# A change to a kernel

A Trainium2 kernel in raw Bass for eight cores. Each change is traced through the code before it is run; then its result is given, and at the end why.

## The inputs

From the reference program:

~~~python
kernel_name = 'mk_seq_postln_d2_jaxref_r8_f47f8d'
~~~

The reference program's inputs, by name, type and shape, before any split over the cores:

~~~text
L0_attn_x: float32 [4, 512, 256]
L0_attn_q_a_w: float32 [256, 192]
L0_attn_q_a_ln_w: float32 [192]
L0_attn_q_b_w: float32 [192, 3072]
L0_attn_kv_a_w: float32 [256, 128]
L0_attn_kv_a_ln_w: float32 [64]
L0_attn_kv_b_w: float32 [64, 4096]
L0_attn_o_w: float32 [2048, 256]
L0_ffn_gate_w: int32 [1024, 256]
L0_ffn_gate_scale: float32 [1024]
L0_ffn_up_w: int32 [1024, 256]
L0_ffn_up_scale: float32 [1024]
L0_ffn_down_w: int32 [256, 1024]
L0_ffn_down_scale: float32 [256]
L1_attn_w_qkv: float32 [256, 768]
L1_attn_w_out: float32 [256, 256]
L1_ffn_up_kernel: float32 [256, 1024]
L1_ffn_up_bias: float32 [1024]
L1_ffn_down_kernel: float32 [1024, 256]
L1_ffn_down_bias: float32 [256]
~~~

## The kernel

This version passes the check below. Parts that the changes do not touch are left out, as marked.

~~~python
from contextlib import ExitStack
import numpy as np
import concourse.bass as bass
from concourse import mybir
F32 = mybir.dt.float32
BF16 = mybir.dt.bfloat16
F32R = mybir.dt.float32r
U32 = mybir.dt.uint32
ALU = mybir.AluOpType
ACT = mybir.ActivationFunctionType
AX = mybir.AxisListType
P = 128
NCORES = 8
B, T, D = 4, 512, 256
SHARE = NCORES // B
TT = T // P
KD = D // P
H = 16
NP = H // 2
LN_EPS, RMS_EPS = 1e-5, 1e-6
NOPE, ROPE, VH, LAT, QL = 128, 64, 128, 64, 192
# ... lines 22 to 26 left out
QOFF = (0, P, 0, 0)
PT_ROW = (TT - 1) * P
# ... lines 29 to 35 left out
GH = H // GROUPS
I = 1024
KI = I // P
ZERO = 128.0
HD = D // H
OWN = P // SHARE
TO = T // SHARE
TOT = TO // P
HALF = T // 2
ROWS = 32
HG = P // ROWS
NG = H // HG
# ... lines 48 to 58 stand in the diff
BUFS = 4
LAG0, LAG1 = 3, 4
# ... lines 61 to 67 stand in the diff
C_SEL, C_SELPAD, C_DEN, C_SIGN, C_HALF = C_BF, C_BF + OWN, C_BF + OWN + 2 * P, C_BF + OWN + 3 * P, C_BF + OWN + 3 * P + 1
C_ALL = C_HALF + 1
V_GATE, V_UP, V_BIAS, V_LNQ, V_ALL = 0, KI, 2 * KI, 3 * KI, 3 * KI + 2
R_DOWN, R_BIAS, R_LNKV, R_ALL = 0, D, 2 * D, 2 * D + LAT
class Chain:
    def __init__(self, engine, sem):
        self.engine, self.sem, self.n = engine, sem, 0
# ... lines 75 to 79 left out
class Norm:
    def __init__(self, sem, stage):
# ... lines 82 to 86 left out
        self.ln_done = sem(stage + "_ln_done")
class Prep:
    def __init__(self, sem):
        self.consts_loaded = sem("consts_loaded")
        self.bf_ready = sem("bf_ready")
        self.warm = sem("warm")
        self.root_chain = sem("root_chain")
# ... lines 94 to 100 stand in the diff
        self.wk_loaded = sem("wk_loaded")
        self.wv_loaded = sem("wv_loaded")
# ... lines 103 to 113 left out
        self.l1w_loaded = sem("l1w_loaded")
# ... lines 115 to 124 left out
        self.fp4_step = [sem(f"fp4_step{m}") for m in range(2)]
        self.fp4_offsets = sem("fp4_offsets")
# ... lines 127 to 150 left out
        self.maxed = sem(stage + "_maxed")
        self.exped = sem(stage + "_exped")
        self.probs_T = sem(stage + "_probs_T")
        self.pT_copied = [sem(stage + f"_pT{i}_copied") for i in range(3)]
        self.pv_done = sem(stage + "_pv_done")
        self.inverted = sem(stage + "_inverted")
# ... lines 157 to 161 left out
        self.scaled = sem(stage + "_scaled")
# ... lines 163 to 171 left out
class Mha(Norm):
    def __init__(self, sem, stage):
        Norm.__init__(self, sem, stage)
        self.proj_out = sem(stage + "_proj_out")
# ... lines 176 to 198 stand in the diff
        self.ctx_kept = sem(stage + "_ctx_kept")
        self.sums_out = sem(stage + "_sums_out")
        self.inverted = sem(stage + "_inverted")
        self.sums_spread = sem(stage + "_sums_spread")
        self.ctx_ready = sem(stage + "_ctx_ready")
def build(nc, w, out):
    ctx = ExitStack()
    with ctx:
        def sb(name, shape, dt=F32):
            return ctx.enter_context(nc.sbuf_tensor(name, shape, dt))
        def sem(name):
# ... lines 210 to 220 stand in the diff
        warm_bf = res[:, 0, :].bitcast(BF16)
        bn6 = sb("bn6", [P, TT, 6])
        mv = sb("mv", [P, TT, 2])
        lnv = sb("lnv", [P, TT])
        rstd = sb("rstd", [P, TT])
        late = sb("late", [P, 2 * KD * I + 2 * KD * NG * P + KD * D + NG * D])
        ident, ident_bf = consts[:, C_IDENT:C_IDENT + P], consts_bf[:, C_IDENT:C_IDENT + P]
        causal_bf = consts_bf[:, C_CAUSAL:C_CAUSAL + P]
        ownrow_bf = consts_bf[:, C_OWNROW:C_OWNROW + 2 * P]
        owncol_bf = consts_bf[:, C_OWNCOL:C_OWNCOL + OWN]
# ... lines 231 to 237 stand in the diff
        lnkv = prows[:, R_LNKV:R_LNKV + LAT]
        eps_ln, eps_rms = eps[:, 0:1], eps[:, 1:2]
        arena = sb("arena", [P, 25988])
        arena_r = sb("arena_r", [P, 14336], F32R)
        def view(memory, at, dims):
            v = memory[:, at:at + int(np.prod(dims))]
            names = "abcd"[:len(dims)]
            if len(dims) == 1:
                return v
            return v.rearrange(f"p ({' '.join(names)}) -> p {' '.join(names)}", **dict(zip(names, dims)))
        class At:
            def __init__(self, memory, at=0):
                self.memory, self.at = memory, at
            def take(self, dims):
                v = view(self.memory, self.at, dims)
                self.at += int(np.prod(dims))
                assert self.at <= self.memory.shape[1], (self.at, dims)
                return v
# ... lines 256 to 262 stand in the diff
        assert H * QL <= 2 * n4 <= H * QL + GH * D
        a, r = At(arena), At(arena_r)
        w_hi, w_lo = r.take([NP, 2, 2, P]), r.take([NP, 2, P])
        qn_hi, qn_lo = r.take([2, T]), r.take([2, T])
        codes_at = r.at
# ... lines 268 to 272 left out
        a.at = pT_at.at
# ... lines 274 to 290 left out
        amax, steps4, floor4, unit4, back4 = (a.take([2, NB]) for _ in range(5))
# ... lines 292 to 295 left out
        q_at = r.at
        gate = f.take([BUFS, HALF])
        h_whole = f.take([BUFS, HALF])
        o = At(arena, fp4_at)
        offsets = [o.take([NB, BS]) for _ in range(2)]
# ... lines 301 to 314 stand in the diff
        ctx1 = f.take([NG, TO])
        ctx1n = f.take([NG, TO])
        inverse_rows = f.take([2, TOT * HG, ROWS])
        newton4 = f.take([4, TT])
        assert f.at <= fp4_at
        def w4_natural(m):
# ... lines 321 to 333 stand in the diff
            return bank[6 + i % 2][:, TO:TO + TOT * HG]
        def inverse_of(i):
            return bank[6 + i % 2][:, TO + TOT * HG:TO + 2 * TOT * HG]
# ... lines 337 to 345 stand in the diff
        m1, f1, m2, f2 = Mla(sem, "mla"), Ffn(sem, "ffn0"), Mha(sem, "mha"), Ffn(sem, "ffn1")
        stored = sem("stored")
        block = ctx.enter_context(nc.Block())
        @block.sync
        def _(sp):
            sp.dma_start(xT[:], w["xT"]).then_inc(g.xT_loaded, 16)
            sp.dma_start(wqa, w["wqa"]).then_inc(g.qa_loaded, 16)
            sp.dma_start(lnkv, w["prows"][:, R_LNKV:R_LNKV + LAT].broadcast_to([P, LAT])).then_inc(g.tables_loaded, 16)
# ... lines 354 to 369 left out
            for i in range(GROUPS):
                of = slice(GH * i, GH * i + GH)
                sp.dma_start(owT[:, of, :], w["owT"][:, of, :]).then_inc(g.ow_loaded[i], 16)
            sp.dma_start(consts[:, C_OWNROW:C_ALL], w["consts"][:, C_OWNROW:C_ALL]).then_inc(g.consts_rest, 16)
            sp.dma_start(prows[:, 0:R_LNKV], w["prows"][:, 0:R_LNKV].broadcast_to([P, R_LNKV])).then_inc(g.prows_loaded, 16)
            sp.dma_start(x_tok[:], w["x_tok"]).then_inc(g.x_loaded, 16)
            sp.wait_ge(g.folded, GROUPS)
            sp.dma_start(fp4[0], w["fp4_up"]).then_inc(g.fp4_loaded[0], 16)
# ... lines 378 to 384 stand in the diff
                sp.dma_start(out[:, t, :], x_tok[:, t, :]).then_inc(stored, 16)
            sp.wait_ge(stored, 16 * TOT)
        @block.gpsimd
# ... lines 388 to 394 stand in the diff
                m, part = divmod(part, CAST_PARTS)
                if part == 0:
                    pool.wait_ge(g.ints_loaded[m], 16)
                of = slice(part * KD * I // CAST_PARTS, (part + 1) * KD * I // CAST_PARTS)
                pool.tensor_scalar(codes[m][:, of], codes[m][:, of].bitcast(F32), -ZERO, None, ALU.add).then_inc(g.ints_cast, 1)
            for n in range(NP):
                for hh in range(2):
                    for q in range(TT):
                        pool.wait_ge(m1.inverted, 3 * (2 * n + hh) + (1, 1, 2, 3)[q])
# ... lines 404 to 406 left out
                    if n == hh == 0:
                        for m, name in enumerate(("gate_codes", "up_codes", "down_codes")):
                            pool.dma_start(codes[m], w[name]).then_inc(g.ints_loaded[m], 16)
# ... lines 410 to 415 stand in the diff
            root = Chain(pool, g.root_chain)
            def newton(z, half, tiles, nth):
                of = slice(half * tiles // 2, (half + 1) * tiles // 2)
# ... lines 419 to 422 left out
                for step in range(ROOT_STEPS):
# ... lines 424 to 428 left out
                    root.did(pool.tensor_scalar(t, t, 1.5, None, ALU.add))
                    root.wait()
                    if step < ROOT_STEPS - 1:
# ... lines 432 to 451 stand in the diff
                pool.tensor_scalar(fp4[m], fp4[m], FP4_MAX / 2, -FP4_MAX / 2, ALU.min, ALU.max).then_inc(g.fp4_step[m], 1)
            def fp4_scale(m):
                pool.wait_ge(g.fp4_step[m], 4)
                blocks = fp4[m].rearrange("p (n k) -> p n k", k=BS)
                pool.tensor_tensor(blocks, blocks, back4[:, m, :].unsqueeze(2).broadcast_to([P, NB, BS]), ALU.mult)\
# ... lines 457 to 465 stand in the diff
            for m in range(2):
                pool.wait_ge(g.fp4_rounded, BACK_PARTS * (m + 1))
                pool.tensor_copy(w4_natural(m), offsets[m].rearrange("p n k -> p (n k)")).then_inc(g.fp4_ready, 1)
        @block.tensor
        def _(pe):
            def transposed(z, source, half, ready):
                for t in (2 * half, 2 * half + 1):
                    pe.wait_ge(ready, t + 1)
                    for k in range(KD):
                        at = k * HALF + t % 2 * P
                        last = pe.transpose(bank[half][:, at:at + P], source[:, t, k * P:(k + 1) * P], ident)
                last.then_inc(z.xs_T, 1)
# ... lines 478 to 632 left out
            def ffn(z, halves, inputs, hidden, ups, downs, lag):
                steps = halves * KI
                for u in range(steps + lag):
# ... lines 636 to 638 left out
                    if u < steps:
# ... lines 640 to 644 left out
                        for m, weights in enumerate(ups):
                            to = bank[2 + u % BUFS][:, m * HALF:(m + 1) * HALF]
# ... lines 647 to 658 left out
                    for t in range(2):
                        for part in range(2):
                            to, first, end = (bank[6 + half], 0, 1) if halves == 2 else (bank[6 + t], t, t)
                            last = pe.matmul(to[:, t * D:(t + 1) * D],
                                             hidden[:, (u - lag) % BUFS, part, t * P:(t + 1) * P], downs[:, i, :],
                                             start=(i == part == 0 and t == first), stop=(i == KI - 1 and part == 1 and t == end))
                        if halves == 1 and i == KI - 1 and t == 0:
                            last.then_inc(z.h_used, 1)
                    last.then_inc(z.h_used, 1)
# ... lines 668 to 750 stand in the diff
                    last = pe.matmul(sums1_of(i)[:, t * HG:(t + 1) * HG], ctx1[:, i, t * P:(t + 1) * P], den_rows[:, ::ROWS],
                                     start=True, stop=True)
                last.then_inc(z.sums_out, 1)
            def spread(i):
                pe.wait_ge(z.inverted, 2 * i + 2)
                for t in range(TOT):
                    last = pe.matmul(spread1_of(i)[:, t * P:(t + 1) * P],
# ... lines 758 to 787 stand in the diff
                    for i in groups:
                        last = pe.matmul(bank[t][:, 0:D], ctx1n[:, i, t * P:(t + 1) * P], wo1[:, i, :],
# ... lines 790 to 798 stand in the diff
            projected((NG - 1,))
            keep_busy(BUSY[0])
            pe.wait_ge(m2.res_done, TOT)
            for t in range(TOT):
                pe.wait_ge(m2.ln_done, t + 1)
# ... lines 804 to 810 left out
        def _(act):
            act.dma_start(params[:], w["params"]).then_inc(g.params_loaded, 16)
            copy = lambda to, src, scale=1.0: act.activation(to, src, ACT.Copy, scale=scale)
            act.preload_act_table_set("natural_log_exp_and_others")
            def inverse_deviation(z, half, tiles, nth):
# ... lines 816 to 819 left out
                act.activation(rstd[:, of], lnv[:, of], ACT.Exp, scale=-0.5).then_inc(z.rstd_ready, 1)
# ... lines 821 to 823 left out
            for t in range(TT):
                act.wait_ge(z.qa_out, t + 1)
# ... lines 826 to 832 stand in the diff
            act.wait_ge(z.rms_log, 2)
            act.activation(rms, lnr, ACT.Exp, scale=-0.5).then_inc(z.rms_ready, 1)
# ... lines 835 to 900 left out
                        nope(n + 1, 1)
# ... lines 902 to 910 stand in the diff
                copy(inputs[0][:, :, half * HALF:(half + 1) * HALF], banked(half)).then_inc(z.xT_hi, 1)
            def high_hidden(z, u, hidden):
# ... lines 913 to 915 left out
                copy(hidden[:, u % BUFS, 0, :], h_whole[:, u % BUFS, :]).then_inc(z.h_hi, 1)
# ... lines 917 to 919 left out
            for u in range(2 * KI + 1):
                if u < 2 * KI:
                    act.wait_ge(z.h_in, u + 1)
                    act.activation(gate[:, u % BUFS, :], bank[2 + u % BUFS][:, 0:HALF], ACT.Silu,
                                   scale=params[:, V_GATE + u % KI:V_GATE + u % KI + 1]).then_inc(z.gated, 1)
# ... lines 925 to 929 left out
            z = m2
# ... lines 931 to 984 stand in the diff
            copy(ctx1[:, NG - 1, :], ctx1_of(NG - 1)).then_inc(z.ctx_kept, 1)
# ... lines 986 to 988 left out
            for t in range(TOT):
                act.wait_ge(z.xs_T, t + 1)
                copy(x_parts1[0][:, :, t * P:(t + 1) * P], bank[t][:, 0:D].rearrange("p (k c) -> p k c", k=KD)).then_inc(z.xT_hi, 1)
            act.preload_act_table_set("gelu_apprx_tanh_and_others")
            for u in range(KI + 1):
                if u < KI:
# ... lines 995 to 997 left out
                    act.activation(h_whole[:, u % BUFS, :], bank[2 + u % BUFS][:, 0:TO], ACT.Gelu_apprx_tanh,
                                   bias=params[:, V_BIAS + u:V_BIAS + u + 1]).then_inc(z.h_whole, 1)
# ... lines 1000 to 1005 left out
        def _(dve):
# ... lines 1007 to 1146 left out
            def fp4_back(part):
                m, part = divmod(part, BACK_PARTS)
                cols = slice(part * KD * I // BACK_PARTS, (part + 1) * KD * I // BACK_PARTS)
                dve.wait_ge(g.fp4_step[m], 5)
                dve.transpose(offsets[m].rearrange("p n k -> p (n k)")[:, cols], fp4[m][:, cols]).then_inc(g.fp4_rounded, 1)
# ... lines 1152 to 1251 left out
            sums(1)
            statistics(z, 1, TT)
# ... lines 1254 to 1317 stand in the diff
                dve.wait_ge(z.proj_out, t + 1)
                dve.tensor_tensor(res[:, t, :], bank[t][:, 0:D], x_own[:, t, :], ALU.add).then_inc(z.res_done, 1)
# ... lines 1320 to 1378 left out
    twice = np.concatenate([q_b, q_b[P:]], axis=0)
# ... lines 1380 to 1393 left out
    for name, at in (("wq1", 0), ("wk1", D)):
        heads = qkv[:, at:at + D].reshape(D, H, 1, HD)
        shared[name] = _tiled(np.concatenate([heads, heads], axis=2).reshape(D, H * ROWS))
    shared["wv1"] = _tiled(qkv[:, 2 * D:])
# ... lines 1398 to 1404 left out
    for core in range(NCORES):
        batch, share = divmod(core, SHARE)
        maps.append(dict(shared, x_tok=np.ascontiguousarray(_tiled(x[batch])), xT=np.ascontiguousarray(_tiled(x[batch].T)),
                         consts=_constants(share)))
# ... lines 1409 to 1416 left out
    for core in range(NCORES):
# ... lines 1418 to 1421 left out
~~~

## The check

Each version is built for the chip and then run in the instruction-level simulator with its race detector on. The run must end, and the outputs must be finite and agree with the reference within bounds. A version can fail by a data race, a semaphore race, a deadlock, NaN or inf, wrong values, a read of memory that it has not written, or a refusal by the build. The simulator fills memory that was never written with NaN and refuses most reads of bytes that still belong to an earlier tile.

## Change 1, to the kernel above

~~~diff
--- before.py
+++ after.py
@@ -48,11 +48,13 @@
 KEYS = tuple(2 * P * (t + 1) for t in range(TOT))
 SPAN = tuple(TO - OWN * j for j in range(TT))
 PT_BUFS = 2 * HG
+PAIRS1 = H // 2
 BS = 32
 AMAX_PARTS = 4
 BACK_PARTS = 4
-OFFSET_PARTS, PAUSE = 4, 2
-BACK_AT = (4, 5, 6, 7, 10, 11, 12, 13)
+OFFSET_PARTS = 4
+EARLY_ROUNDS, ROUND_PARTS = 2, 8
+BACKS = (0, 0, 1, 1, 1, 1, 1, 3)
 NB = 2048 // BS
 ROUND = 1.5 * 2.0 ** 22
 FP4_MAX = 6.0
@@ -61,7 +63,6 @@
 NEG = -3.0e38
 ROOT_GUESS, ROOT_STEPS = 1.835257e-20, 3
 CAST_PARTS = 8
-CLEAR_PARTS = 4
 CAST_FROM = 6
 WARM, BUSY = 10, (9, 2, 5)
 C_IDENT, C_CAUSAL, C_OWNROW, C_OWNCOL, C_BF = 0, P, 2 * P, 4 * P, 4 * P + OWN
@@ -94,7 +95,7 @@
         self.var_safe = sem("var_safe")
         self.guessed = sem("guessed")
         self.cleared = sem("cleared")
-        self.apart_cleared = sem("apart_cleared")
+        self.even_ready = sem("even_ready")
         self.xT_loaded = sem("xT_loaded")
         self.qa_loaded = sem("qa_loaded")
         self.params_loaded = sem("params_loaded")
@@ -176,23 +177,23 @@
         self.xs_T = sem(stage + "_xs_T")
         self.xT_ready = sem(stage + "_xT_ready")
         self.own_T = sem(stage + "_own_T")
+        self.own_T_first = sem(stage + "_own_T_first")
+        self.own_T_second = sem(stage + "_own_T_second")
         self.own_out = sem(stage + "_own_out")
-        self.ownT_d = sem(stage + "_ownT_d")
         self.own_kept = sem(stage + "_own_kept")
         self.q_out = sem(stage + "_q_out")
         self.k_out = sem(stage + "_k_out")
         self.v_out = sem(stage + "_v_out")
         self.q_first = sem(stage + "_q_first")
         self.q_ready = sem(stage + "_q_ready")
-        self.q_apart_d = sem(stage + "_q_apart_d")
-        self.q_apart_a = sem(stage + "_q_apart_a")
         self.k_first = sem(stage + "_k_first")
         self.k_ready = sem(stage + "_k_ready")
         self.v_ready = sem(stage + "_v_ready")
         self.rows_out = sem(stage + "_rows_out")
         self.maxed = sem(stage + "_maxed")
         self.exped = sem(stage + "_exped")
-        self.probs_T = sem(stage + "_probs_T")
+        self.first_T = sem(stage + "_first_T")
+        self.second_T = sem(stage + "_second_T")
         self.pT_first = sem(stage + "_pT_first")
         self.pT_second = sem(stage + "_pT_second")
         self.pv_done = sem(stage + "_pv_done")
@@ -210,11 +211,11 @@
             return ctx.enter_context(nc.semaphore(name))
         consts = sb("consts", [P, C_ALL])
         consts_bf = sb("consts_bf", [P, C_BF], BF16)
-        zeros_bf = sb("zeros_bf", [P, 2 * P], BF16)
         params = sb("params", [P, V_ALL])
         prows = sb("prows", [P, R_ALL])
         eps = sb("eps", [P, 2])
         lnq_s = sb("lnq_s", [P, 2])
+        even_scale = sb("even_scale", [P, 1])
         x_tok = sb("x_tok", [P, TT, D])
         xT = sb("xT", [P, KD, T])
         res = sb("res", [P, TT, D])
@@ -231,7 +232,7 @@
         sel = consts[:, C_SEL:C_SEL + OWN]
         selpad = consts[:, C_SELPAD:C_SELPAD + 2 * P].rearrange("p (a c) -> p a c", a=2)
         den_rows = consts[:, C_DEN:C_DEN + P]
-        sign, half_scale = consts[:, C_SIGN:C_SIGN + 1], consts[:, C_HALF:C_HALF + 1]
+        sign, odd_scale = consts[:, C_SIGN:C_SIGN + 1], consts[:, C_HALF:C_HALF + 1]
         lnq = params[:, V_LNQ:V_LNQ + 2]
         down_scale = prows[:, R_DOWN:R_DOWN + D]
         down_bias = prows[:, R_BIAS:R_BIAS + D]
@@ -256,7 +257,7 @@
         n4 = KD * I
         l = At(late)
         fp4 = [l.take([n4]) for _ in range(2)]
-        wq1, wk1 = l.take([KD, NG * P]), l.take([KD, NG * P])
+        wq1, wk1 = l.take([KD, 2 * P]), l.take([KD, 2 * P])
         wv1, wo1 = l.take([KD, D]), l.take([NG, D])
         l = At(late)
         wqT, owT = l.take([H, QL]), l.take([H, D])
@@ -301,14 +302,12 @@
         r = At(arena_r, codes_at)
         xoT = f.take([KD, TO])
         x_own = f.take([TOT, D])
-        qA = r.take([NG, TO])
-        kA, kB = r.take([NG, T]), r.take([NG, T])
+        q_hi, q_lo = r.take([2, 2, TO]), r.take([2, 2, TO])
+        k_hi, k_lo = r.take([2, T]), r.take([2, T])
         vaug = f.take([TT, H, ROWS])
-        pT1 = [o.take([TT, TO]) for _ in range(PT_BUFS)]
+        pT1 = o.take([PT_BUFS, TT, TO])
         probs1 = [o.take([sum(KEYS)]) for _ in range(2)]
-        nmax1 = f.take([2, TOT])
-        q_apart = view(arena_r, q_at, [H, TO])
-        assert q_at + H * TO <= codes_at
+        nmax1 = f.take([2, TOT, 2])
         r = At(arena_r, q_at)
         x_parts1 = [r.take([KD, TO]) for _ in range(2)]
         h_parts1 = r.take([BUFS, 2, TO])
@@ -321,13 +320,13 @@
             return (w4_up, w4_down)[m].rearrange("p a b -> p (a b)")
         def probs_of(hh, q):
             return probs[hh][:, sum(PROBS[:q]):sum(PROBS[:q + 1])]
-        bank = [ctx.enter_context(nc.psum_tensor(f"bank{i}", [P, 512], F32)) for i in range(8)]
+        banks = ctx.enter_context(nc.psum_tensor("banks", [P, 8, 512], F32))
+        bank = [banks[:, i, :] for i in range(8)]
         qa_bank, lat_bank = (bank[2], bank[5], bank[6], bank[0]), (bank[5], bank[6], bank[0], bank[2])
         qfold_bank, vo_bank = (bank[3], bank[4], bank[7], bank[7]), (bank[7],) * GROUPS
         scores_bank, pT_bank, fold_bank, n_bank, ctx_bank = bank[0:3], bank[3:5], bank[5], bank[6], bank[7]
         out_banks = (bank[6], bank[1])
-        rows_bank = ((bank[0], bank[1]), (bank[3], bank[2]))
-        k_bank, q_bank, v_bank = ((bank[6], bank[4]), (bank[0], bank[7])), (bank[6], bank[4]), (bank[5], bank[6])
+        k_bank, q_bank, v_bank = (bank[6], bank[7]), (bank[3], bank[4]), (bank[5], bank[6])
         def ctx1_of(i):
             return bank[6 + i % 2][:, 0:TO]
         def sums1_of(i):
@@ -337,9 +336,9 @@
         def spread1_of(i):
             return bank[6 + i % 2][:, 0:TO]
         def rows_of(h, t):
-            return rows_bank[h % 2][t][:, 0:KEYS[t]]
-        def pT1_of(h, t):
-            return bank[4 + t][:, 0:KEYS[t]]
+            return banks[:, 2 * t + h % 2, 0:KEYS[t]]
+        def both_rows(t):
+            return banks[:, 2 * t:2 * t + 2, 0:KEYS[t]]
         def probs1_of(h, t):
             return probs1[h % 2][:, sum(KEYS[:t]):sum(KEYS[:t + 1])]
         g = Prep(sem)
@@ -378,7 +377,14 @@
             sp.wait_ge(g.wvo_out, 1)
             sp.dma_start(fp4[1], w["fp4_down"]).then_inc(g.fp4_loaded[1], 16)
             sp.wait_ge(g.wvo_out, GROUPS)
-            for to, name in ((wq1, "wq1"), (wk1, "wk1"), (wv1, "wv1"), (wo1, "wo1")):
+            for to, name in ((wk1, "wk1"), (wq1, "wq1")):
+                once = to.rearrange("p k (i r e d) -> p k i r e d", i=2, r=HG, e=2)
+                twice = w[name].rearrange("p k (i e r c) -> p k i e r c", i=2, e=2, r=HG)
+                for k in range(KD):
+                    for i in range(2):
+                        for e in range(2):
+                            sp.dma_start(once[:, k, i, :, e, :], twice[:, k, i, e, :, 0:HD]).then_inc(g.l1w_loaded, 16)
+            for to, name in ((wv1, "wv1"), (wo1, "wo1")):
                 sp.dma_start(to, w[name]).then_inc(g.l1w_loaded, 16)
             for t in range(TOT):
                 sp.wait_ge(f2.ln_done, t + 1)
@@ -388,7 +394,6 @@
         def _(pool):
             pool.memset(eps[:, 0:1], LN_EPS).then_inc(g.cleared, 1)
             pool.memset(eps[:, 1:2], RMS_EPS).then_inc(g.cleared, 1)
-            pool.memset(zeros_bf[:], 0.0).then_inc(g.cleared, 1)
             pool.wait_ge(g.consts_loaded, 16)
             pool.tensor_copy(consts_bf[:, 0:C_OWNROW], consts[:, 0:C_OWNROW]).then_inc(g.bf_ready, 1)
             def codes_cast(part):
@@ -410,6 +415,7 @@
                     if n == 1 and not hh:
                         pool.wait_ge(g.consts_rest, 16)
                         pool.tensor_copy(consts_bf[:, C_OWNROW:C_BF], consts[:, C_OWNROW:C_BF]).then_inc(g.bf_ready, 1)
+                        pool.tensor_tensor(even_scale[:], sign, odd_scale, ALU.add).then_inc(g.even_ready, 1)
                     for u in range(2 * (2 * n + hh) - CAST_FROM, 2 * (2 * n + hh) - CAST_FROM + 2):
                         if 0 <= u < 3 * CAST_PARTS:
                             codes_cast(u)
@@ -432,20 +438,25 @@
                         root.did(pool.tensor_tensor(y, t, y, ALU.mult))
                     else:
                         pool.tensor_tensor(rstd[:, of], t, y, ALU.mult).then_inc(z.rstd_ready, 1)
-            def fp4_round(m, step):
-                blocks = fp4[m].rearrange("p (n k) -> p n k", k=BS)
-                op, by = ((ALU.add, offsets[m]), (ALU.subtract, offsets[m]),
-                          (ALU.mult, unit4[:, m, :].unsqueeze(2).broadcast_to([P, NB, BS])))[step]
-                if step:
-                    pool.wait_ge(g.fp4_step[m], step)
-                else:
-                    pool.wait_ge(g.fp4_offsets, OFFSET_PARTS * (m + 1))
-                pool.tensor_tensor(blocks, blocks, by, op).then_inc(g.fp4_step[m], 1)
+            def fp4_round(m, step, parts=1):
+                for part in range(parts):
+                    of = slice(part * NB // parts, (part + 1) * NB // parts)
+                    blocks = fp4[m].rearrange("p (n k) -> p n k", k=BS)[:, of, :]
+                    op, by = ((ALU.add, offsets[m][:, of, :]), (ALU.subtract, offsets[m][:, of, :]),
+                              (ALU.mult, unit4[:, m, of].unsqueeze(2).broadcast_to([P, NB // parts, BS])))[step]
+                    if part == 0 and step:
+                        pool.wait_ge(g.fp4_step[m], step)
+                    elif part == 0:
+                        pool.wait_ge(g.fp4_offsets, OFFSET_PARTS * (m + 1))
+                    last = pool.tensor_tensor(blocks, blocks, by, op)
+                last.then_inc(g.fp4_step[m], 1)
             newton(m1, 1, TT, 1)
             pool.wait_ge(m1.ln_done, TT)
             pool.memset(vaug.rearrange("p a b c -> p (a b c)"), 0.0).then_inc(g.cleared, 1)
-            pool.wait_ge(g.cleared, 4)
+            pool.wait_ge(g.cleared, 3)
             pool.memset(vaug[:, :, :, HD:HD + 1], 1.0).then_inc(g.cleared, 1)
+            for step in range(EARLY_ROUNDS):
+                fp4_round(0, step, ROUND_PARTS)
             newton(f1, 0, TT, 2)
             def fp4_clip(m):
                 pool.wait_ge(g.fp4_step[m], 3)
@@ -457,9 +468,7 @@
                     .then_inc(g.fp4_step[m], 1)
             pool.wait_ge(f1.ln_done, TT)
             for m in range(2):
-                for step in range(3):
-                    if m == 0 and step == PAUSE:
-                        pool.wait_ge(m2.q_apart_d, 6)
+                for step in range(0 if m else EARLY_ROUNDS, 3):
                     fp4_round(m, step)
                 fp4_clip(m)
                 fp4_scale(m)
@@ -668,83 +677,87 @@
             pe.wait_ge(g.ints_cast, 3 * CAST_PARTS)
             ffn(f1, 2, x_parts, h_parts, (wg, wu), wd, LAG0)
             z = m2
-            pe.wait_ge(g.l1w_loaded, 64)
+            pe.wait_ge(g.l1w_loaded, 288)
             pe.wait_ge(g.consts_rest, 16)
             pe.wait_ge(g.bf_ready, 2)
-            def keys_out(half, groups):
-                for i in groups:
-                    to = k_bank[half][i // 2][:, (i % 2) * HALF:(i % 2 + 1) * HALF]
+            def keys_out(half):
+                for i in range(2):
                     for k in range(KD):
-                        last = pe.matmul(to, wk1[:, k, i * P:(i + 1) * P], xT[:, k, half * HALF:(half + 1) * HALF],
+                        last = pe.matmul(k_bank[half][:, i * HALF:(i + 1) * HALF], wk1[:, k, i * P:(i + 1) * P],
+                                         xT[:, k, half * HALF:(half + 1) * HALF], start=(k == 0), stop=(k == KD - 1))
+                last.then_inc(z.k_out, 1)
+            def queries_out(t):
+                for i in range(2):
+                    for k in range(KD):
+                        last = pe.matmul(q_bank[t][:, i * P:(i + 1) * P], wq1[:, k, i * P:(i + 1) * P], xoT[:, k, t * P:(t + 1) * P],
                                          start=(k == 0), stop=(k == KD - 1))
-                    if i % 2:
-                        last.then_inc(z.k_out, 1)
+                last.then_inc(z.q_out, 1)
             def values_out(half):
                 for t in (2 * half, 2 * half + 1):
                     for k in range(KD):
                         last = pe.matmul(v_bank[half][:, (t % 2) * D:(t % 2 + 1) * D], xT[:, k, t * P:(t + 1) * P],
                                          wv1[:, k, :], start=(k == 0), stop=(k == KD - 1))
                 last.then_inc(z.v_out, 1)
-            pe.wait_ge(z.xT_ready, 1)
-            pe.wait_ge(f1.scaled, 1)
-            keys_out(0, range(NG))
-            values_out(0)
-            transposed(z, x_tok, 1, f1.ln_done)
-            for k in range(KD):
-                for t in range(TT):
-                    last = pe.matmul(bank[2][:, k * TO + t * OWN:k * TO + (t + 1) * OWN], x_tok[:, t, k * P:(k + 1) * P], sel,
-                                     start=True, stop=True)
-            last.then_inc(z.own_T, 1)
-            pe.wait_ge(z.xT_ready, 2)
-            pe.wait_ge(f1.scaled, 2)
-            keys_out(1, (0, 1))
-            pe.wait_ge(z.ownT_d, 1)
-            for i in range(NG):
-                if i % 2 == 0:
-                    pe.wait_ge(z.k_ready, i // 2 + 1)
-                to = q_bank[i // 2][:, (i % 2) * TO:(i % 2 + 1) * TO]
+            def own_turned(half):
                 for k in range(KD):
-                    last = pe.matmul(to, wq1[:, k, i * P:(i + 1) * P], xoT[:, k, :], start=(k == 0), stop=(k == KD - 1))
-                if i % 2:
-                    last.then_inc(z.q_out, 1)
-            keys_out(1, (2, 3))
-            pe.wait_ge(z.q_ready, 1)
-            values_out(1)
+                    for t in (2 * half, 2 * half + 1):
+                        last = pe.matmul(bank[2][:, k * TO + t * OWN:k * TO + (t + 1) * OWN], x_tok[:, t, k * P:(k + 1) * P], sel,
+                                         start=True, stop=True)
+                last.then_inc(z.own_T, 1)
             def own_rows():
-                pe.wait_ge(z.k_ready, 4)
+                pe.wait_ge(z.k_ready, 2)
                 for t in range(TOT):
-                    for c in range(2):
-                        last = pe.matmul(bank[7][:, t * D:(t + 1) * D], selpad[:, c, :], x_tok[:, 2 * t + c, :],
-                                         start=(c == 0), stop=(c == 1))
+                    for k in range(KD):
+                        last = pe.transpose(bank[7][:, t * D + k * P:t * D + (k + 1) * P], xoT[:, k, t * P:(t + 1) * P], ident)
                 last.then_inc(z.own_out, 1)
-            def rows(h, t):
-                if h >= 2:
-                    pe.wait_ge(z.exped, TOT * (h - 2) + t + 1)
-                to = rows_of(h, t)
-                for keys in (kA, kB):
-                    pe.matmul(to, q_apart[:, h, t * P:(t + 1) * P], keys[:, h // HG, 0:KEYS[t]], start=keys is kA, stop=False)
-                pe.matmul(to[:, KEYS[t] - 2 * P:KEYS[t]], ident_bf, ownrow_bf, start=False, stop=True).then_inc(z.rows_out, 1)
-            def transpose_rows(h, t):
-                pe.wait_ge(z.exped, TOT * h + t + 1)
+            def both_scored(p, t):
+                if p:
+                    pe.wait_ge(z.exped, 4 * (p - 1) + 2 * t + 2)
+                i, e = p // 4, p // 2 % 2
+                pe.wait_ge(z.q_ready, 2 * t + e + 1)
+                pe.wait_ge(z.k_ready, t + 1)
+                for queries, keys in ((q_hi, k_hi), (q_hi, k_lo), (q_lo, k_hi)):
+                    for h in (2 * p, 2 * p + 1):
+                        of = slice(ROWS * (h % HG), ROWS * (h % HG) + ROWS)
+                        pe.matmul(rows_of(h, t), queries[of, e, i, t * P:(t + 1) * P], keys[of, i, 0:KEYS[t]],
+                                  start=(queries is q_hi and keys is k_hi), stop=False)
+                for h in (2 * p, 2 * p + 1):
+                    last = pe.matmul(rows_of(h, t)[:, KEYS[t] - 2 * P:KEYS[t]], ident_bf, ownrow_bf, start=False, stop=True)
+                last.then_inc(z.rows_out, 1)
+            def transpose_first(p):
+                pe.wait_ge(z.exped, 4 * p + 2)
+                pe.wait_ge(z.q_ready, 4)
+                if p:
+                    pe.wait_ge(z.pT_first, p)
+                for x in range(2):
+                    for j in range(2):
+                        at = (2 * x + j) * P
+                        last = pe.transpose(bank[4][:, at:at + P], probs1_of(2 * p + x, 0)[:, j * P:(j + 1) * P], ident)
+                last.then_inc(z.first_T, 1)
+            def transpose_second(h):
+                pe.wait_ge(z.exped, 4 * (h // 2) + 3 + h % 2)
+                pe.wait_ge(z.v_ready, 1)
                 if h:
-                    pe.wait_ge((z.pT_first, z.pT_second)[t], h)
-                for j in range(2 * t + 2):
-                    last = pe.transpose(pT1_of(h, t)[:, j * P:(j + 1) * P], probs1_of(h, t)[:, j * P:(j + 1) * P], ident)
-                last.then_inc(z.probs_T, 1)
-            def weighted(i):
-                pe.wait_ge(z.pT_first, HG * (i + 1))
-                pe.wait_ge(z.pT_second, HG * (i + 1))
-                pe.wait_ge(z.v_ready, 2)
-                if i == 1:
-                    pe.wait_ge(z.own_kept, 1)
-                if i >= 2:
-                    pe.wait_ge(z.ctx_ready, i - 1)
+                    pe.wait_ge(z.pT_second, h)
                 for j in range(TT):
+                    last = pe.transpose(bank[5][:, j * P:(j + 1) * P], probs1_of(h, 1)[:, j * P:(j + 1) * P], ident)
+                last.then_inc(z.second_T, 1)
+            def weighted(i, part):
+                if part == 0:
+                    pe.wait_ge(z.pT_first, 2 * (i + 1))
+                    pe.wait_ge(z.pT_second, HG * (i + 1))
+                    pe.wait_ge(z.v_ready, 2)
+                    if i == 1:
+                        pe.wait_ge(z.own_kept, 1)
+                    if i >= 2:
+                        pe.wait_ge(z.ctx_ready, i - 1)
+                for j in (2 * part, 2 * part + 1):
                     for r in range(HG):
                         h = HG * i + r
                         last = pe.matmul(ctx1_of(i)[ROWS * r:ROWS * r + ROWS, j * OWN:TO], vaug[:, j, h, :],
-                                         pT1[h % PT_BUFS][:, j, j * OWN:TO], start=(j == 0), stop=(j == TT - 1))
-                last.then_inc(z.pv_done, 1)
+                                         pT1[:, h % PT_BUFS, j, j * OWN:TO], start=(j == 0), stop=(j == TT - 1))
+                if part:
+                    last.then_inc(z.pv_done, 1)
             def sums_out(i):
                 pe.wait_ge(z.ctx_kept, i + 1)
                 for t in range(TOT):
@@ -758,30 +771,6 @@
                                      inverse_rows[:, i % 2, t * HG:(t + 1) * HG, :].rearrange("p a b -> p (a b)"), ident,
                                      start=True, stop=True)
                 last.then_inc(z.sums_spread, 1)
-            pe.wait_ge(z.q_apart_d, 3)
-            pe.wait_ge(z.q_apart_a, 1)
-            pe.wait_ge(z.k_ready, 3)
-            pe.wait_ge(z.v_ready, 1)
-            for h in range(2):
-                for t in range(TOT):
-                    rows(h, t)
-            for h in range(H):
-                if h + 2 == H // 2:
-                    pe.wait_ge(z.q_apart_d, 6)
-                    pe.wait_ge(z.q_apart_a, 2)
-                    pe.wait_ge(z.k_ready, 4)
-                for t in range(TOT):
-                    if h + 2 < H:
-                        rows(h + 2, t)
-                    transpose_rows(h, t)
-                if h == 1:
-                    own_rows()
-                if h % HG == 0 and h:
-                    weighted(h // HG - 1)
-                if h % HG == 2 and h > HG:
-                    sums_out(h // HG - 1)
-                if h % HG == 3 and h > HG:
-                    spread(h // HG - 1)
             def projected(groups):
                 pe.wait_ge(z.ctx_ready, groups[-1] + 1)
                 for t in range(TOT):
@@ -790,9 +779,46 @@
                                          start=(i == 0), stop=(i == NG - 1))
                     if i == NG - 1:
                         last.then_inc(z.proj_out, 1)
-            pe.wait_ge(z.exped, TOT * H)
-            projected(range(NG - 2))
-            weighted(NG - 1)
+            own_turned(0)
+            pe.wait_ge(z.xT_ready, 1)
+            pe.wait_ge(f1.scaled, 1)
+            keys_out(0)
+            pe.wait_ge(z.own_T_first, 1)
+            queries_out(0)
+            transposed(z, x_tok, 1, f1.ln_done)
+            own_turned(1)
+            pe.wait_ge(z.xT_ready, 2)
+            both_scored(0, 0)
+            pe.wait_ge(f1.scaled, 2)
+            keys_out(1)
+            pe.wait_ge(z.own_T_second, 1)
+            queries_out(1)
+            values_out(0)
+            both_scored(0, 1)
+            values_out(1)
+            for p in range(PAIRS1):
+                if p + 1 < PAIRS1:
+                    both_scored(p + 1, 0)
+                transpose_first(p)
+                if p == PAIRS1 - 1:
+                    projected(range(NG - 2))
+                if p % 2 == 0 and p > 2:
+                    spread(p // 2 - 2)
+                if p % 2 == 0 and p:
+                    weighted(p // 2 - 1, 0)
+                if p % 2 and p > 1:
+                    sums_out(p // 2 - 1)
+                transpose_second(2 * p)
+                if p + 1 < PAIRS1:
+                    both_scored(p + 1, 1)
+                transpose_second(2 * p + 1)
+                if p % 2 == 0 and p:
+                    weighted(p // 2 - 1, 1)
+                if p == 0:
+                    own_rows()
+            spread(NG - 2)
+            weighted(NG - 1, 0)
+            weighted(NG - 1, 1)
             projected((NG - 2,))
             sums_out(NG - 1)
             spread(NG - 1)
@@ -826,7 +852,7 @@
                 copy(qkv[:, t, :], qa_bank[t][:, 0:QA]).then_inc(z.qa_a, 1)
                 for c, of in enumerate((slice(0, QL), slice(QL, QL + LAT))):
                     act.activation(sq[:, t, of], qa_bank[t][:, of], ACT.Square, accum_out=ssq[:, c, t:t + 1]).then_inc(z.sums_ready, 1)
-            act.wait_ge(g.cleared, 3)
+            act.wait_ge(g.cleared, 2)
             act.wait_ge(z.sums_ready, 2 * TT)
             for c, width in enumerate((QL, LAT)):
                 act.activation(lnr[:, c, :], ssq[:, c, :], ACT.Ln, bias=eps_rms, scale=1.0 / width).then_inc(z.rms_log, 1)
@@ -902,9 +928,6 @@
             copy_probs(NP - 1, 1)
             contexts_kept(NP - 1)
             act.wait_ge(z.n_out, NP)
-            for part in range(CLEAR_PARTS):
-                of = slice(part * H // CLEAR_PARTS, (part + 1) * H // CLEAR_PARTS)
-                copy(q_apart[:, of, :], zeros_bf[:].unsqueeze(1).broadcast_to([P, H // CLEAR_PARTS, TO])).then_inc(g.apart_cleared, 1)
             inverse_deviation(m1, 0, TT, 1)
             def high_inputs(z, half, inputs):
                 act.wait_ge(z.xs_T, half + 1)
@@ -931,54 +954,59 @@
             def inputs_kept(half):
                 act.wait_ge(z.xs_T, half + 1)
                 copy(xT[:, :, half * HALF:(half + 1) * HALF], banked(half)).then_inc(z.xT_ready, 1)
-            def keys_kept(half, banks=range(NG // 2)):
-                for i in banks:
-                    act.wait_ge(z.k_out, 2 * half + i + 1)
-                    copy(kA[:, 2 * i:2 * i + 2, half * HALF:(half + 1) * HALF],
-                         k_bank[half][i][:, :].rearrange("p (a b) -> p a b", a=2)).then_inc(z.k_first, 1)
+            def keys_kept(half):
+                act.wait_ge(z.k_out, half + 1)
+                copy(k_hi[:, :, half * HALF:(half + 1) * HALF], k_bank[half].rearrange("p (a b) -> p a b", a=2)).then_inc(z.k_first, 1)
+            def queries_kept(t):
+                act.wait_ge(z.q_out, t + 1)
+                for e, scale in enumerate((even_scale[:], odd_scale)):
+                    act.activation(q_hi[:, e, :, t * P:(t + 1) * P], q_bank[t][:, 0:2 * P].rearrange("p (a b) -> p a b", a=2),
+                                   ACT.Copy, scale=scale).then_inc(z.q_first, 1)
             def values_kept(half):
                 act.wait_ge(z.v_out, half + 1)
-                act.wait_ge(g.cleared, 5)
+                act.wait_ge(g.cleared, 4)
                 copy(vaug[:, 2 * half:2 * half + 2, :, 0:HD],
-                     v_bank[half][:, :].rearrange("p (t h d) -> p t h d", t=2, h=H)).then_inc(z.v_ready, 1)
+                     v_bank[half].rearrange("p (t h d) -> p t h d", t=2, h=H)).then_inc(z.v_ready, 1)
+            def exps1(h, t):
+                act.wait_ge(z.maxed, TOT * (h // 2) + t + 1)
+                if h >= 2 and t == 0:
+                    act.wait_ge(z.first_T, h // 2)
+                if h >= 2 and t == 1:
+                    act.wait_ge(z.second_T, h - 1)
+                act.activation(probs1_of(h, t), rows_of(h, t), ACT.Exp, bias=nmax1[:, h // 2 % 2, t, h % 2:h % 2 + 1]).then_inc(z.exped, 1)
+            def copy_second(h):
+                act.wait_ge(z.second_T, h + 1)
+                if h >= PT_BUFS:
+                    act.wait_ge(z.pv_done, (h - PT_BUFS) // HG + 1)
+                copy(pT1[:, h % PT_BUFS, :, P:2 * P], bank[5].rearrange("p (j c) -> p j c", j=TT)).then_inc(z.pT_second, 1)
             act.wait_ge(g.consts_rest, 16)
+            act.wait_ge(g.even_ready, 1)
             inputs_kept(0)
+            act.wait_ge(z.own_T, 1)
+            copy(xoT[:, :, 0:P], bank[2].rearrange("p (a b) -> p a b", a=KD)[:, :, 0:P]).then_inc(z.own_T_first, 1)
             inverse_deviation(f1, 1, TT, 1)
             keys_kept(0)
+            queries_kept(0)
+            inputs_kept(1)
+            for h in range(2):
+                exps1(h, 0)
+            keys_kept(1)
+            queries_kept(1)
             values_kept(0)
-            inputs_kept(1)
-            keys_kept(1, (0,))
-            for i in range(NG // 2):
-                act.wait_ge(z.q_out, i + 1)
-                act.activation(qA[:, 2 * i:2 * i + 2, :], q_bank[i][:, :].rearrange("p (a b) -> p a b", a=2), ACT.Copy,
-                               scale=sign).then_inc(z.q_first, 1)
-            def last_apart(i):
-                act.wait_ge(z.q_ready, i + 1)
-                of, groups = slice(ROWS * (HG - 1), P), slice(2 * i, 2 * i + 2)
-                copy(q_apart.rearrange("p (i r) t -> p i r t", r=HG)[of, groups, HG - 1, :], qA[of, groups, :].bitcast(F32))\
-                    .then_inc(z.q_apart_a, 1)
-            act.wait_ge(g.apart_cleared, CLEAR_PARTS)
-            last_apart(0)
-            keys_kept(1, (1,))
-            last_apart(1)
+            for h in range(2):
+                exps1(h, 1)
             values_kept(1)
-            def exps1(h, t):
-                act.wait_ge(z.maxed, TOT * h + t + 1)
-                if h >= 2:
-                    act.wait_ge(z.probs_T, TOT * (h - 2) + t + 1)
-                act.activation(probs1_of(h, t), rows_of(h, t), ACT.Exp, bias=nmax1[:, h % 2, t:t + 1]).then_inc(z.exped, 1)
-            for t in range(TOT):
-                exps1(0, t)
-            for h in range(H):
-                for t in range(TOT):
-                    if h + 1 < H:
-                        exps1(h + 1, t)
-                act.wait_ge(z.probs_T, TOT * h + 2)
-                if h >= PT_BUFS:
-                    act.wait_ge(z.pv_done, (h - PT_BUFS) // HG + 1)
-                copy(pT1[h % PT_BUFS][:, :, P:2 * P], pT1_of(h, 1).rearrange("p (j c) -> p j c", j=TT)).then_inc(z.pT_second, 1)
-                if h % HG == 1 and h > HG:
-                    i = h // HG - 1
+            for p in range(PAIRS1):
+                if p + 1 < PAIRS1:
+                    for h in (2 * p + 2, 2 * p + 3):
+                        exps1(h, 0)
+                for h in (2 * p, 2 * p + 1):
+                    copy_second(h)
+                if p + 1 < PAIRS1:
+                    for h in (2 * p + 2, 2 * p + 3):
+                        exps1(h, 1)
+                if p % 2 == 0 and p:
+                    i = p // 2 - 1
                     act.wait_ge(z.pv_done, i + 1)
                     copy(ctx1[:, i, :], ctx1_of(i)).then_inc(z.ctx_kept, 1)
             act.wait_ge(z.pv_done, NG)
@@ -1254,64 +1282,63 @@
             normalise(z, 1, TT, x_tok)
             z = m2
             dve.wait_ge(g.consts_rest, 16)
-            def low_keys(half, banks):
-                for i in banks:
-                    dve.wait_ge(z.k_first, 2 * half + i + 1)
-                    of = (slice(None), slice(2 * i, 2 * i + 2), slice(half * HALF, (half + 1) * HALF))
-                    dve.tensor_tensor(kB[of], k_bank[half][i][:, :].rearrange("p (a b) -> p a b", a=2), kA[of].bitcast(F32),
-                                      ALU.subtract).then_inc(z.k_ready, 1)
-            low_keys(0, (0, 1))
-            dve.wait_ge(z.own_T, 1)
-            copy(xoT.rearrange("p a b -> p (a b)"), bank[2][:, :]).then_inc(z.ownT_d, 1)
-            low_keys(1, (0,))
-            for i in range(NG // 2):
-                groups = slice(2 * i, 2 * i + 2)
-                dve.wait_ge(z.q_first, i + 1)
-                dve.scalar_tensor_tensor(qA[:, groups, :], q_bank[i][:, :].rearrange("p (a b) -> p a b", a=2),
-                                         half_scale, qA[:, groups, :].bitcast(F32), ALU.mult, ALU.add)\
-                    .then_inc(z.q_ready, 1)
-                dve.wait_ge(z.q_ready, i + 1)
-                dve.wait_ge(g.apart_cleared, CLEAR_PARTS)
-                for r in range(HG - 1):
-                    of = slice(ROWS * r, ROWS * r + ROWS)
-                    copy(q_apart.rearrange("p (i r) t -> p i r t", r=HG)[of, groups, r, :], qA[of, groups, :].bitcast(F32))\
-                        .then_inc(z.q_apart_d, 1)
-            low_keys(1, (1,))
-            def maxima1(h, t):
-                dve.wait_ge(z.rows_out, TOT * h + t + 1)
-                dve.tensor_reduce(nmax1[:, h % 2, t:t + 1], rows_of(h, t), AX.X, ALU.max, negate=True).then_inc(z.maxed, 1)
-            def copy_first(h):
-                dve.wait_ge(z.probs_T, TOT * h + 1)
+            def low_keys(half):
+                dve.wait_ge(z.k_first, half + 1)
+                of = (slice(None), slice(None), slice(half * HALF, (half + 1) * HALF))
+                dve.tensor_tensor(k_lo[of], k_bank[half].rearrange("p (a b) -> p a b", a=2), k_hi[of].bitcast(F32),
+                                  ALU.subtract).then_inc(z.k_ready, 1)
+            def low_queries(t):
+                dve.wait_ge(z.q_first, 2 * t + 2)
+                for e, scale in enumerate((even_scale[:], odd_scale)):
+                    of = (slice(None), e, slice(None), slice(t * P, (t + 1) * P))
+                    dve.scalar_tensor_tensor(q_lo[of], q_bank[t][:, 0:2 * P].rearrange("p (a b) -> p a b", a=2), scale,
+                                             q_hi[of].bitcast(F32), ALU.mult, ALU.subtract).then_inc(z.q_ready, 1)
+            def maxima1(p, t):
+                dve.wait_ge(z.rows_out, TOT * p + t + 1)
+                dve.tensor_reduce(nmax1[:, p % 2, t, :], both_rows(t), AX.X, ALU.max, negate=True).then_inc(z.maxed, 1)
+            def copy_first(p):
+                dve.wait_ge(z.first_T, p + 1)
+                h = 2 * p
                 if h >= PT_BUFS:
                     dve.wait_ge(z.pv_done, (h - PT_BUFS) // HG + 1)
-                copy(pT1[h % PT_BUFS][:, 0:2, 0:P], pT1_of(h, 0).rearrange("p (j c) -> p j c", j=2)).then_inc(z.pT_first, 1)
+                copy(pT1[:, h % PT_BUFS:h % PT_BUFS + 2, 0:2, 0:P],
+                     bank[4].rearrange("p (x j c) -> p x j c", x=2, j=2)).then_inc(z.pT_first, 1)
             def inverses1(i):
                 dve.wait_ge(z.sums_out, i + 1)
                 dve.reciprocal(inverse_of(i), sums1_of(i)).then_inc(z.inverted, 1)
                 dve.wait_ge(z.inverted, 2 * i + 1)
-                copy(inverse_rows[:, i % 2, :, :], inverse_of(i).unsqueeze(2).broadcast_to([P, TOT * HG, ROWS]))                    .then_inc(z.inverted, 1)
+                copy(inverse_rows[:, i % 2, :, :], inverse_of(i).unsqueeze(2).broadcast_to([P, TOT * HG, ROWS]))\
+                    .then_inc(z.inverted, 1)
             def contexts1(i):
                 dve.wait_ge(z.sums_spread, i + 1)
                 dve.tensor_tensor(ctx1n[:, i, :], ctx1[:, i, :], spread1_of(i), ALU.mult).then_inc(z.ctx_ready, 1)
-            for h in range(2):
-                for t in range(TOT):
-                    maxima1(h, t)
-            for h in range(H):
-                if h + 2 < H:
-                    maxima1(h + 2, 0)
-                copy_first(h)
-                if h + 2 < H:
-                    maxima1(h + 2, 1)
-                if h == 1:
+            low_keys(0)
+            low_queries(0)
+            dve.wait_ge(z.own_T, 2)
+            copy(xoT[:, :, P:2 * P], bank[2].rearrange("p (a b) -> p a b", a=KD)[:, :, P:2 * P]).then_inc(z.own_T_second, 1)
+            maxima1(0, 0)
+            low_keys(1)
+            low_queries(1)
+            maxima1(0, 1)
+            backs = 0
+            for p in range(PAIRS1):
+                if p + 1 < PAIRS1:
+                    maxima1(p + 1, 0)
+                copy_first(p)
+                if p + 1 < PAIRS1:
+                    maxima1(p + 1, 1)
+                if p == 0:
                     dve.wait_ge(z.own_out, 1)
-                    copy(x_own.rearrange("p a b -> p (a b)"), bank[7][:, :]).then_inc(z.own_kept, 1)
-                if h % HG == 3 and h > HG:
-                    inverses1(h // HG - 1)
-                if h % HG == 0 and h > HG:
-                    contexts1(h // HG - 2)
-                if h in BACK_AT:
-                    fp4_back(BACK_AT.index(h))
-            contexts1(NG - 2)
+                    copy(x_own.rearrange("p a b -> p (a b)"), bank[7]).then_inc(z.own_kept, 1)
+                if p % 2 and p > 1:
+                    inverses1(p // 2 - 1)
+                if p % 2 == 0 and p > 2:
+                    contexts1(p // 2 - 2)
+                if p == PAIRS1 - 1:
+                    contexts1(NG - 2)
+                for _ in range(BACKS[p]):
+                    fp4_back(backs)
+                    backs += 1
             inverses1(NG - 1)
             contexts1(NG - 1)
             for t in range(TOT):
~~~

### Trace

1. The hunks, in order.
- Constants: PAIRS1 = 8, EARLY_ROUNDS = 2, ROUND_PARTS = 8, BACKS; PAUSE, BACK_AT and CLEAR_PARTS go.
- Semaphores: five removed (apart_cleared, ownT_d, q_apart_d, q_apart_a, probs_T) and five added (even_ready, own_T_first, own_T_second, first_T, second_T).
- SBUF: zeros_bf goes, even_scale comes; wq1/wk1 shrink to [2, 256]; q_hi/q_lo/k_hi/k_lo replace qA/kA/kB/q_apart; pT1 becomes one view; nmax1 grows from 4 to 8 words.
- PSUM: one `banks` tensor, sliced; k_bank is 6,7, q_bank 3,4, v_bank 5,6; score rows 0..3.
- SP: 16 small weight loads plus 2.
- Pool: memset removed, even_scale sum, split and early fp4 rounds, pause removed.
- PE, ACT, DVE: attention runs by head pairs.

2. Weight loads. `twice` is (i e r c) with 2·2·4·32 = 512, so the head is 8i+4e+r; `once` is (i r e d) with 2·4·2·16 = 256. Each DMA moves [128, 4, 16], with partitions in dim 0 on the SBUF side. The host doubles each head's columns, so 0:HD is one copy. Count: 2·2·2·2 + 2 = 18, and 18·16 = 288 = `pe.wait_ge(g.l1w_loaded, 288)`. The `late` takes end at 4096+512+512+512+1024 = 6656 of 7680. The loads still follow `wvo_out, GROUPS`.

3. Do the two heads sharing a 32-row block stay apart? Head h has i=h//8, e=h//4%2, r=h%4; for pair p that is `i, e = p // 4, p // 2 % 2`, with rows ROWS*(h%HG). Keys in block r hold e=0 in 16 rows and e=1 in 16. The old query was sign·q rounded, then half_scale·q added: high part in one half and remainder in the other, hence sign=(s,−s), half=(0,s). Then even_scale = sign+half = (s,0) and odd_scale = (0,s). Each masks the other head. The constant builder is left out, but these values fit the old formula. Products hi·hi, hi·lo, lo·hi remain; lo·lo is negligible.

4. even_scale: Pool writes it after consts_rest; ACT waits `even_ready, 1`; DVE reads it after q_first, which ACT raises later. Closed.

5. `cleared`: the eps memsets give 2, vaug 3, ones 4. The waits became 2, 3 and 4. Any further wait on it in left-out lines is not visible.

6. Space. arena_r: 4·1024 = 4096 against the former 5120 words from codes_at. pT1 keeps 8192 words. nmax1 adds 4 words in front of `assert f.at <= fp4_at`; the base of f and fp4_at are left out, so this margin cannot be formed.

7. Prelude on PE, and its banks.
- own_turned(0) writes bank 2. The f1 hidden reads of banks 2..5 precede its last down matmuls, which PE has waited for. Its x_tok half 0 is covered if the half-0 transpose, in left-out lines, precedes it; no printed line after ffn issues it, yet xT_ready 1 needs it.
- ACT copies half 0 and raises own_T_first; PE waits for that before queries_out(0), hence before own_turned(1) rewrites bank 2.
- keys_out(0) fills bank 6 after f1.scaled 1; queries_out(0) fills bank 3.
- transposed half 1 uses bank 1; xT_ready 2 precedes both_scored(0,0) on banks 0,1.
- both_scored(0,1) takes banks 2,3: own_T_second frees 2, and q_ready ≥ 3 includes both low_queries(0) reads of bank 3.
- values_out(1) in bank 6 follows k_ready 1. transpose_first(0) in bank 4 waits q_ready 4; transpose_second in bank 5 waits v_ready 1; own_rows in bank 7 waits k_ready 2.
- ACT and DVE never share a bank at once here: DVE waits q_first 2t+2 and k_first half+1.

8. Does the prelude lock? ACT: input 0, own first, deviation, keys 0, queries 0, input 1, exps (0,0) and (1,0), keys 1. PE issues own_turned(0), keys, queries, transpose, own_turned(1), both_scored(0,0), keys_out(1). DVE: low 0, own second, maxima(0,0), low 1. Each wait points to earlier work on the other queue. No cycle.

9. Counts in the pair loop. After pair p, t=0, exped is 4p+2; then 4p+3 and 4p+4. both_scored waits 4(p−1)+2t+2; transpose_first 4p+2; transpose_second 4(h//2)+3+h%2. They match. rows_out and maxed run (p,t) in order with 2p+t+1. probs reuse: first_T ≥ h//2, second_T ≥ h−1. nmax1 alternates by p%2, and the next score set follows exped. pT slot reuse at h=8 waits pv_done 1.

10. Context groups. weighted(0) runs at p=2, (1) at 4, (2) at 6, (3) at the end. Part 0 to part 1 leaves an accumulation open in bank 6 or 7; between come only transpose_second (bank 5) and both_scored (banks 2,3). Four heads use four quadrants, which the Trainium skill's PSUM page treats as independent zero regions. At p=4: spread(0) needs inverted 2 from DVE p=3, which needs sums_out(0) at p=3 and ctx_kept 1 from ACT p=2. At p=6 weighted(2) needs ctx_ready 1, given by DVE p=4. At p=7 projected(0,1) needs ctx_ready 2, from DVE p=6; banks 0,1 are free by exped 30. DVE's contexts1(2) at p=7 waits spread(2), issued after the PE loop, which no longer needs DVE beyond inverses1(2). BACKS sums to 8.

11. Row tiles: do 32-row matmuls at 0/32/64/96 hurt? The Trainium skill's TensorE page allows those starts. Two heads of a pair take different banks, 2t and 2t+1; the next pair waits for exped. The full-height ident matmul follows in program order. The skill's PSUM page warns of different row tiles of one mode in one bank, which does not occur concurrently here.

12. New operands. tensor_reduce reads [P, 2, K] over two banks into [P, 2]; the skill allows several banks in one read. scalar_tensor_tensor keeps one PSUM tensor input. Copy with pointer scale was used before.

13. Early rounds. Steps 0 and 1 cover 8 blocks each; the increment sits on the last part. Pool's cores each take instructions in order, so the last part's completion covers the earlier ones. The loop later starts at step 2 and waits fp4_step 2. Can Pool block newton(f1, 0)? It waits fp4_offsets 4; DVE's place for these parts is left out. If they came after f1's first normalise, there would be a lock; nothing printed shows that.

14. own_rows transposes xoT into bank 7 at t·D+k·P, giving [token, feature] as x_own expects; own_kept is still waited before weighted(1).

15. No printed line fails. The riskiest new access is both_scored(0,1) on bank 3, closed by `pe.wait_ge(z.q_ready, 2 * t + e + 1)`. Residual doubt is the unseen offsets position and the f.at margin. The forecast is a pass.

Verdict before the run: it passes the check (chance of passing: 77 in 100).

### Result

The version passed the check. It also gave the right result on a Trainium2 chip.

## Why change 1 passed

A near version failed with a data race:

~~~text
PsumBankConflict: PSUM bank conflict (core 0): DVE READ(banks) and the earlier Activation READ(banks) both use PSUM bank 3, partitions 0-31, and nothing orders them: the earlier instruction is Activation instruction #199 and engine DVE is only synchronized with Activation instructions through #198.
Prior Instruction I-2523 : ACT Activation out=[dt.float32r@arena_r_set+8704:[[14336, 128], [256, 2], [1, 128]]] in=[dt.float32@banks_set+1536:[[4096, 128], [1, 256]], 0, dt.float32@consts_set+1025:[[1026, 128], [1, 1]], 0] func=ActivationFunctionType.Copy  update:S[mha_q_first]++1
[cut]
~~~

From that version to this one:

~~~diff
--- before.py
+++ after.py
@@ -1289,6 +1289,6 @@
                                   ALU.subtract).then_inc(z.k_ready, 1)
             def low_queries(t):
+                dve.wait_ge(z.q_first, 2 * t + 2)
                 for e, scale in enumerate((even_scale[:], odd_scale)):
-                    dve.wait_ge(z.q_first, 2 * t + e + 1)
                     of = (slice(None), e, slice(None), slice(t * P, (t + 1) * P))
                     dve.scalar_tensor_tensor(q_lo[of], q_bank[t][:, 0:2 * P].rearrange("p (a b) -> p a b", a=2), scale,
~~~

The place where the change could most easily have broken is PSUM bank 3. `q_bank[0]` is `bank[3]`, and two engines now read it in turn. In `queries_kept(0)` ACT makes two reads of `q_bank[t][:, 0:2 * P]`, one per scale, each raising `q_first` by one. In `low_queries(0)` DVE reads the same columns twice.

In the near version DVE waited `2 * t + e + 1` inside the loop. For t=0, e=0 that is 1, so DVE's first read could start while ACT's second read of bank 3 was still unordered. The message says so: DVE is synchronised only through Activation #198, and the prior instruction is #199, which reads `banks_set+1536` (3·512, bank 3) and uses the scale at `consts_set+1025`, the last column, `odd_scale`. That is the e=1 activation.

The passing line `dve.wait_ge(z.q_first, 2 * t + 2)`, placed before the loop, makes DVE wait for both ACT reads: 2 for t=0, 4 for t=1. The rule, that two engines may not use one bank and quadrant unordered even when both only read, is in the message and in the Trainium skill's PSUM page, which measured ScalarE-read with VectorE-read raising the collision on the chip. The near version on a chip: not run.

The trace in hindsight. The forecast was right. Step 7 decided it: "DVE waits q_first 2t+2 and k_first half+1" names the line that the near version lacked. Step 15 ranked another access first, `both_scored(0,1)` on bank 3; that was not where the near version failed.

Step 13 is right that "the last part's completion covers the earlier ones": a Pool instruction completes only when all eight cores are done with it, and each core finishes its share of one instruction before it starts the next. Its words "Steps 0 and 1 cover 8 blocks each" are false: `NB` is 64 and `ROUND_PARTS` is 8, so each part covers 8 blocks and each step covers all 64. Parts here split the free dimension, so each core rereads its own partitions.

Steps 3 (constant builder), 6 (base of `f`) and 13 (offsets position) rested on left-out lines. The result settles that values are right, space suffices and no lock occurs.

To carry over. When a change makes two engines each read one PSUM bank and quadrant several times, and nothing else orders those reads, check that the second engine's first read waits for the first engine's last read, not for the matching one, since two reads also conflict.
